# A change to a kernel

A Trainium2 kernel in raw Bass. Each change is traced through the code before it is run; then its result is given, and at the end why.

## The inputs

From the reference program:

~~~python
kernel_name = 'mk_macaron_d2_jaxref_r8_daa5a9'
~~~

The reference program's inputs, by name, type and shape:

~~~text
L0_attn_q: float32 [16, 256, 128]
L0_attn_w_qs: float32 [128, 1024]
L0_attn_w_ks: float32 [128, 1024]
L0_attn_w_vs: float32 [128, 1024]
L0_attn_w_rel_pos_k: float32 [192, 1024]
L0_attn_rel_embed_bias: float32 [1, 8, 1, 128]
L0_attn_rel_pos_bias: float32 [1, 8, 1, 128]
L0_attn_w_out: float32 [1024, 128]
L0_attn_b_out: float32 [128]
L0_ffn_wqkv: float32 [2, 128, 1536]
L0_ffn_q_scale: float32 [2, 64]
L0_ffn_k_scale: float32 [2, 64]
L0_ffn_wo: float32 [2, 512, 128]
L0_ffn_ln_g: float32 [2, 128]
L0_ffn_ln_b: float32 [2, 128]
L0_ffn_w1: float32 [2, 128, 682]
L0_ffn_b1: float32 [2, 682]
L0_ffn_w2: float32 [2, 341, 128]
L0_ffn_b2: float32 [2, 128]
L1_attn_in_w: float32 [128, 512]
L1_attn_in_b: float32 [512]
L1_attn_conv_w: float32 [4, 1, 256]
L1_attn_conv_b: float32 [256]
L1_attn_A: float32 [256, 16]
L1_attn_Dp: float32 [256]
L1_attn_B_w: float32 [256, 16]
L1_attn_B_b: float32 [16]
L1_attn_C_w: float32 [256, 16]
L1_attn_C_b: float32 [16]
L1_attn_dt_w: float32 [256, 256]
L1_attn_dt_b: float32 [256]
L1_attn_out_w: float32 [256, 128]
L1_attn_out_b: float32 [128]
L1_ffn_centroids: float32 [64, 128]
L1_ffn_expert_biases: float32 [64]
L1_ffn_Ws_up: float32 [128, 64]
L1_ffn_Ws_down: float32 [64, 128]
L1_ffn_W_up: float32 [64, 128, 64]
L1_ffn_W_down: float32 [64, 64, 128]
~~~

## The kernel

This version passes the check below. Parts that the changes do not touch are left out, as marked.

~~~python
import math
from contextlib import ExitStack
import numpy as np
import concourse.bass as bass
from concourse import mybir
F32 = mybir.dt.float32
BF16 = mybir.dt.bfloat16
ALU = mybir.AluOpType
ACT = mybir.ActivationFunctionType
AX = mybir.AxisListType.X
BATCH, SEQ, DIM = 16, 256, 128
GROUP_SEQS = 2
TOK = GROUP_SEQS * SEQ
TILES = TOK // 128
GROUPS = BATCH // GROUP_SEQS
DEPTH, LH, LD, WINDOW = 2, 8, 64, 64
INNER = LH * LD
HID = 341
HC = [(c * 128, min(128, HID - c * 128)) for c in range(3)]
AH, AD, REL = 8, 128, 192
EXPERTS, EF, TOP_K = 64, 64, 8
# ... lines 22 to 27 stand in the diff
    def mark(self, instruction):
        instruction.then_inc(self.sem, 1)
        self.n += 1
        return self.n
class Chain(Signal):
    def __init__(self, engine, sem):
        super().__init__(sem)
        self.engine = engine
    def link(self, instruction):
        self.engine.wait_ge(self.sem, self.mark(instruction))
class Buffers:
    pass
def allocate(nc, ctx):
    b = Buffers()
    def sb(name, shape, dt=F32):
# ... lines 43 to 49 left out
    b.minus_half = sb("minus_half", [128, 1])
# ... lines 51 to 62 left out
    b.wqkv = sb("wqkv", [128, DEPTH, 3 * INNER])
# ... lines 64 to 91 left out
def shift_rows(nc, b, cols, src):
    v = nc.vector
    first, last = cols.start, cols.stop
    v.tensor_copy(b.xn[0:64, cols], src[0:64, cols])
    v.memset(b.xn[64:128, first:first + 1], 0.0)
    return v.tensor_copy(b.xn[64:128, first + 1:last], src[64:128, first:last - 1])
def keep_busy(nc, b, spare, n):
    for _ in range(n):
        nc.tensor.matmul(bank(b, spare), b.ident_bf[:], b.mask_bf[:, 0:128].unsqueeze(1).broadcast_to([128, 4, 128]), start=True, stop=True)
def bank(b, i, n=1):
    return b.psum[:, i * 512:(i + n) * 512]
def vec(b, name, n=128):
    at = b.vec_at[name]
    return b.vec_cols[0:n, at:at + 1]
class Carve:
    def __init__(self, b):
        self.b, self.at = b, 0
    def __call__(self, columns, dt=F32):
        words = columns if dt == F32 else columns // 2
        piece = self.b.work[:, self.at:self.at + words]
        self.at += words
        assert self.at <= WORK, self.at
        return piece if dt == F32 else piece.bitcast(dt)
def staged(b):
    carve = Carve(b)
    carve.at = WORK - STAGED
    return (carve(2 * 512).rearrange("p (c n) -> p c n", c=2), carve(2 * AH * AD).rearrange("p (c n) -> p c n", c=2),
            carve(DIM)[0:EXPERTS])
def weights(nc, b, A):
    with ExitStack() as ctx:
        sem = lambda name: ctx.enter_context(nc.semaphore(name))
# ... lines 123 to 125 left out
        rope = carve(4 * 2 * LD).rearrange("p (k s d) -> p k s d", k=4, s=2)
        pos, w_rel, centroids = staged(b)
        qk_scale = carve(2 * DEPTH * LD).rearrange("p (k l d) -> p k l d", k=2, l=DEPTH)
        rows_at, vector_loads = [0], []
        def vectors_of(name, source):
            first, n = rows_at[0], source.shape[0]
            for k in range(n):
                b.vec_at[name, k] = first + k
            vector_loads.append((vec_rows[first:first + n, 0:source.shape[1]], source))
# ... lines 135 to 149 left out
        for c, (at, n) in enumerate(HC):
            vectors_of(("b1_value", c), A["L0_ffn_b1"][:, at:at + n])
            vectors_of(("b1_gate", c), A["L0_ffn_b1"][:, HID + at:HID + at + n])
# ... lines 153 to 162 left out
        for l in range(DEPTH):
# ... lines 164 to 168 left out
            for c, (at, n) in enumerate(HC):
                loads += [(b.w2[0:n, l, c], A["L0_ffn_w2"][l, at:at + n, :])]
# ... lines 171 to 188 left out
        with nc.Block() as block:
# ... lines 190 to 197 left out
            def _(pool):
# ... lines 199 to 201 left out
                pool.memset(b.minus_half[:], -0.5)
# ... lines 203 to 211 left out
            def _(dve):
# ... lines 213 to 220 left out
                for l in range(DEPTH):
                    for qk in range(2):
                        sc = qk_scale[:, qk, l]
                        for s in range(2):
                            nc.vector.tensor_tensor(b.rope_w[:, l, 2 * qk, s], rope[:, 2 * qk, s], sc, ALU.mult)
                            nc.vector.tensor_tensor(b.rope_w[:, l, 2 * qk + 1, s, 0:32], rope[:, 2 * qk + 1, s, 0:32], sc[:, 32:64], ALU.mult)
                            nc.vector.tensor_tensor(b.rope_w[:, l, 2 * qk + 1, s, 32:64], rope[:, 2 * qk + 1, s, 32:64], sc[:, 0:32], ALU.mult)
# ... lines 228 to 250 left out
class Norm:
    def __init__(self, nc, b, sem, buffers=None):
# ... lines 253 to 263 left out
    def vector(self, dve, dst, banks, steps=(0, 1)):
        if 1 in steps:
            dve.wait_ge(self.inverse, 1)
            self.nc.vector.tensor_tensor(dst, self.rstd, bank(self.b, banks[0]), ALU.mult).then_inc(self.done, 1)
    def scalar(self, act, banks, steps=(0, 1)):
# ... lines 269 to 272 left out
        if 1 in steps:
            s.preload_act_table_set("natural_log_exp_and_others")
            act.wait_ge(self.variance, 1)
            s.activation(self.rstd, bank(b, banks[1]), ACT.Ln, bias=b.eps[:]).then_inc(self.logged, 1)
            act.wait_ge(self.logged, 1)
            s.activation(self.rstd, self.rstd, ACT.Exp, scale=-0.5).then_inc(self.inverse, 1)
class Semaphores:
    def __init__(self, nc):
        self.nc, self.ctx, self.held = nc, ExitStack(), []
        with nc.semaphore("lowest") as lowest:
            self.first = lowest.num
    def stage(self, prefix):
        def sem(name):
            self.held.append(self.ctx.enter_context(self.nc.semaphore(f"{prefix}_{name}", num=self.first + len(self.held))))
            return self.held[-1]
        return sem
    def clear(self):
        self.nc.all_engine_barrier(sems_to_clear=range(self.first, self.first + len(self.held)))
# ... lines 291 to 333 left out
class Beside:
    def __init__(self, guest):
        self.guest = guest
        self.at = {"tensor": 0, "scalar": 0, "vector": 0, "gpsimd": 0, "sync": 0}
    def steps(self, part, n, upto):
        first = self.at[part]
        last = max(first, upto) if upto else first + n
        last = min(last, self.guest.STEPS) if self.guest else first
        self.at[part] = last
        return range(first, last)
# ... lines 344 to 355 left out
    def sync(self, sp, upto=None):
        for k in self.steps("sync", 0, upto or self.at["vector"]):
# ... lines 358 to 378 left out
class Experts:
# ... lines 380 to 438 left out
    def scalar(self, act, k):
# ... lines 440 to 442 left out
        elif k == 2:
            act.wait_ge(self.chain, 1)
            nc.scalar.activation(self.prob[:], self.aff[:], ACT.Exp, scale=-1.0).then_inc(self.negated, 1)
        elif self.PRELUDE <= k <= self.PRELUDE + PAIRS:
# ... lines 447 to 451 left out
            nc.scalar.activation(self.tanh_h[p % self.turns][0:rows], bank(b, self.ups[p % self.turns])[0:rows], ACT.Tanh, scale=0.5).then_inc(self.tanh, 1)
    def gpsimd(self, pool, k):
        p = k - self.PRELUDE
        if 0 <= p < PAIRS:
# ... lines 456 to 458 left out
            pool.tensor_tensor(h, h, self.weights[p % self.SLOTS], ALU.mult).then_inc(self.gated, 1)
    def load_weights(self, sp, p):
        slot = p % self.SLOTS
        for n in range(2):
            sp.dma_start(self.weights[slot][n * EF:(n + 1) * EF], self.weight_rows[2 * p + n].partition_broadcast(EF)).then_inc(self.spread[slot], 16)
    def sync(self, sp, k):
        p = k - self.PRELUDE + self.SLOTS - 1
        if k == self.PRELUDE - 1:
# ... lines 467 to 469 left out
            for first in range(self.SLOTS - 1):
                self.load_weights(sp, first)
# ... lines 472 to 475 left out
    def vector(self, dve, k):
        nc, b = self.nc, self.b
        v, E = nc.vector, EXPERTS
        spread_out = lambda ap: ap.unsqueeze(2).broadcast_to([128, TILES, E])
        if k < 2:
            self.norm.vector(dve, self.xn, self.norm_banks, steps=(k,))
        elif k == 2:
            self.steps = steps = Chain(dve, self.chain)
            dve.wait_ge(self.affinity, 1)
            steps.link(v.tensor_tensor(self.biased[:], self.aff[:], b.expert_bias[:].unsqueeze(1).broadcast_to([128, TILES, E]), ALU.add))
# ... lines 486 to 488 left out
            for t in range(TILES):
                ins = v.match_replace(self.rest[:, t, :], self.top[:, t, :], self.biased[:, t, :], NEG)
            steps.link(ins)
            steps.link(v.tensor_tensor(self.chosen[:], self.rest[:], self.biased[:], ALU.not_equal))
        elif k == 3:
            steps, prob = self.steps, self.prob
            dve.wait_ge(self.negated, 1)
            steps.link(v.tensor_scalar(prob[:], prob[:], 1.0, None, ALU.add))
            steps.link(v.reciprocal(prob[:], prob[:]))
            steps.link(v.tensor_tensor(prob[:], prob[:], self.chosen[:], ALU.mult))
            steps.link(v.tensor_reduce(self.total, prob[:], AX, ALU.add))
            steps.link(v.tensor_scalar(self.total, self.total, 1e-8, None, ALU.add))
            steps.link(v.reciprocal(self.inverse, self.total))
            v.tensor_tensor(prob[:], prob[:], spread_out(self.inverse), ALU.mult).then_inc(self.routed, 1)
# ... lines 503 to 505 left out
        elif k <= self.PRELUDE + PAIRS:
# ... lines 507 to 511 left out
            v.scalar_tensor_tensor(out=self.gate_h[p % 3][0:rows], in0=self.tanh_h[p % self.turns][0:rows], scalar=1.0,
                                   in1=bank(b, self.ups[p % self.turns])[0:rows], op0=ALU.add, op1=ALU.mult).then_inc(self.silu, 1)
        elif k == self.STEPS - 1:
            dve.wait_ge(self.down, PAIRS + 1)
            v.scalar_tensor_tensor(out=b.x_late[:], in0=bank(b, self.sum_bank), scalar=0.25, in1=b.x_late[:],
                                   op0=ALU.mult, op1=ALU.add).then_inc(self.done, 1)
def first_and_third(nc, b, sems, name, weight_rows, early, late, load=None, transfers=([], None), carry=None, ahead=None, tail=None):
# ... lines 519 to 522 left out
    if early:
        space = FFN_SPACE if name == "third" or late else 0
        assert carve.at <= space
# ... lines 526 to 529 left out
def second(nc, b, sems, scratch, early, late):
    carve = Carve(b)
    beside = Beside(StateSpace(nc, b, sems.stage("ssm"), carve, scratch[1], alone=not early) if late else None)
    if early:
        attn_stage(nc, b, sems.stage("attn"), scratch[0], beside, carve.at)
    beside.rest(nc)
    sems.clear()
class StateSpace:
# ... lines 538 to 540 left out
    C_SLOTS = 5
    STEPS = PRELUDE + SCANS + 2 + 2
    class Tail:
        def __init__(self, nc, b, sem, bank_at):
            self.nc, self.b, self.bank_at = nc, b, bank_at
            self.steps, self.y_ready, self.out, self.added = sem("gate_steps"), sem("gated_ready"), sem("state_out_ready"), sem("state_out_added")
            carve = Carve(b)
            self.gated, self.x_c = (carve(2 * TOK).rearrange("p (c n) -> p c n", c=2) for _ in range(2))
            self.sums = b.pair[:].rearrange("p (c n) -> p c n", c=2)
# ... lines 550 to 554 left out
        def vector(self, dve):
            b, v = self.b, self.nc.vector
            gating = Chain(dve, self.steps)
            for c in range(2):
                gating.link(v.scalar_tensor_tensor(out=self.x_c[:, c], in0=self.x_c[:, c], scalar=vec(b, ("Dp", c)), in1=self.sums[:, c],
                                                   op0=ALU.mult, op1=ALU.add))
                v.tensor_tensor(self.gated[:, c], self.x_c[:, c], self.gated[:, c], ALU.mult).then_inc(self.y_ready, 1)
        def vector_done(self, dve):
            b = self.b
            dve.wait_ge(self.out, 1)
            self.nc.vector.scalar_tensor_tensor(out=b.x_late[:], in0=bank(b, self.bank_at), scalar=vec(b, ("ssm_out_b", 0)), in1=b.x_late[:],
                                                op0=ALU.add, op1=ALU.add).then_inc(self.added, 1)
        def tensor_done(self, pe):
            pe.wait_ge(self.added, 1)
    def __init__(self, nc, b, sem, carve, c_rows, alone):
# ... lines 570 to 578 left out
        self.spread_b, self.decay, self.driven, self.scanned, self.weighted, self.added = (
            sem("b_spread"), sem("decay_ready"), sem("drive_ready"), sem("scanned"), sem("weighted_ready"), sem("state_added"))
# ... lines 581 to 586 left out
        at = 2 * GROUP_SEQS * width
# ... lines 588 to 594 left out
        self.sums = b.pair[:].rearrange("p (c n) -> p c n", c=2)
# ... lines 596 to 599 left out
    def tensor(self, pe, k):
        nc, b = self.nc, self.b
        spread = lambda out, row: nc.tensor.matmul(out, b.fold32_bf[0:96, row:row + 1].broadcast_to([96, 128]), self.parts[0:96], start=True, stop=True)
# ... lines 603 to 634 left out
    def scalar(self, act, k):
# ... lines 636 to 639 left out
        elif k == 2:
            act.wait_ge(self.padded, 1)
            for c in range(2):
                act.wait_ge(self.projected, c + 1)
                nc.scalar.activation(self.z[:, c, :, 1:1 + SEQ], bank(b, self.BANKS[c]).rearrange("p (s n) -> p s n", s=GROUP_SEQS), ACT.Identity,
                                     bias=vec(b, ("in_b", c))).then_inc(self.z_ready, 1)
            for c in range(2):
                act.wait_ge(self.projected, c + 3)
                nc.scalar.activation(self.gate[:, c], bank(b, self.BANKS[2 + c]), ACT.Silu, bias=vec(b, ("in_b", 2 + c))).then_inc(self.gate_ready, 1)
        elif k == 3:
            for c in range(2):
                act.wait_ge(self.conv_ready, c + 1)
                nc.scalar.activation(self.x_c[:, c], self.conv[:, c], ACT.Silu, bias=vec(b, ("conv_b", c))).then_inc(self.x_ready, 1)
        elif k == 4:
# ... lines 654 to 656 left out
            nc.scalar.activation(self.e, self.e, ACT.Exp, scale=-1.0).then_inc(self.exped, 1)
# ... lines 658 to 662 left out
        elif 0 <= j < self.SCANS:
# ... lines 664 to 667 left out
            nc.scalar.activation(self.decays[j % 2], self.dt[:, j % 2], ACT.Exp, scale=b.A[:, j % 2, j // 2:j // 2 + 1]).then_inc(self.decay, 1)
    def load_c(self, queue, n):
        slot = n % self.C_SLOTS
        if n >= self.C_SLOTS:
            queue.wait_ge(self.weighted, n - self.C_SLOTS + 1)
        queue.dma_start(self.c_sb[slot], self.c_rows[n].partition_broadcast(128)).then_inc(self.c_loaded[slot], 16)
# ... lines 674 to 683 left out
    def weight(self, queue, engine, n):
# ... lines 685 to 687 left out
        engine.tensor_tensor(states, states, self.c_sb[n % self.C_SLOTS].unsqueeze(1).broadcast_to([128, 2, TOK]), ALU.mult).then_inc(self.weighted, 1)
    def gpsimd(self, pool, k):
# ... lines 690 to 693 left out
        elif k == 5:
            pool.memset(self.sums, 0.0).then_inc(self.added, 1)
        elif 3 <= j <= self.SCANS + 1 and j % 2 == 1:
# ... lines 697 to 700 left out
            pool.wait_ge(self.added, n + 1)
            pool.tensor_tensor(self.sums, self.sums, self.state_pairs[n % 2], ALU.add).then_inc(self.added, 1)
    def vector(self, dve, k):
# ... lines 704 to 708 left out
        elif k == 3:
            steps = Chain(dve, self.conv_steps)
            for c in range(2):
# ... lines 712 to 714 left out
                steps.link(v.tensor_scalar(dst, self.z[:, c, :, 0:SEQ], tap(0), None, ALU.mult))
                for n in range(1, CONV):
                    ins = v.scalar_tensor_tensor(out=dst, in0=self.z[:, c, :, n:n + SEQ], scalar=tap(n), in1=dst, op0=ALU.mult, op1=ALU.add)
# ... lines 718 to 721 left out
        elif k == 4:
            bc, rest, high, mid, parts = self.bc, self.rest, self.high, self.mid, self.parts
            split = Chain(dve, self.split_steps)
            dve.wait_ge(self.mixed, 1)
            s = slice(0, 2 * STATES)
            split.link(v.tensor_scalar(bc[s], bank(b, self.BANKS[0])[s], vec(b, ("bc_b", 0), 2 * STATES), None, ALU.add))
            split.link(v.tensor_copy(high[s], bc[s]))
            split.link(v.tensor_tensor(rest[s], bc[s], high[s], ALU.subtract))
            split.link(v.tensor_copy(mid[s], rest[s]))
# ... lines 731 to 734 left out
            for c in range(2):
                ins = v.tensor_scalar(self.dt[:, c], bank(b, self.BANKS[1 - c]), vec(b, ("dt_b", c)), None, ALU.add)
            ins.then_inc(self.dt_in, 1)
        elif k == 5:
            softplus = Chain(dve, self.softplus_steps)
            dve.wait_ge(self.exped, 1)
            v.tensor_scalar(self.w, self.e, 1.0, None, ALU.add).then_inc(self.plus_one, 1)
            dve.wait_ge(self.plus_one, 1)
            softplus.link(v.scalar_tensor_tensor(out=self.e, in0=self.w, scalar=-1.0, in1=self.e, op0=ALU.add, op1=ALU.subtract))
            softplus.link(v.scalar_tensor_tensor(out=self.dt, in0=self.dt, scalar=0.0, in1=self.e, op0=ALU.max, op1=ALU.subtract))
            dve.wait_ge(self.logged, 1)
            v.tensor_tensor(self.dt, self.dt, self.u, ALU.add).then_inc(self.dt_ready, 1)
            dve.wait_ge(self.dt_ready, 1)
            v.tensor_tensor(self.u, self.dt, self.x_c, ALU.mult).then_inc(self.u_ready, 1)
        elif 0 <= j <= self.SCANS + 1:
            if j == 0:
                dve.wait_ge(self.u_ready, 1)
            if 1 <= j <= self.SCANS:
# ... lines 753 to 755 left out
                if i >= 4 and i % 2 == 0:
                    dve.wait_ge(self.added, i // 2)
                drive = bank(b, self.BANKS[i % 2])
                for q in range(GROUP_SEQS):
                    at = slice(q * SEQ, (q + 1) * SEQ)
                    ins = v.tensor_tensor_scan(self.states[i % 4][:, at], self.decays[i % 2][:, at], drive[:, at], 0.0, ALU.mult, ALU.add)
                ins.then_inc(self.scanned, 1)
            if j < self.SCANS:
                dve.wait_ge(self.spread_b, j + 1)
                drive = bank(b, self.BANKS[j % 2])
                v.tensor_tensor(drive, self.u[:, j % 2], drive, ALU.mult).then_inc(self.driven, 1)
            if self.alone and j >= 3 and j % 2 == 1:
                self.weight(dve, v, (j - 3) // 2)
        elif k == self.STEPS - 2 and self.alone:
            dve.wait_ge(self.added, 1 + STATES)
            dve.wait_ge(self.gate_ready, 2)
            gated = Chain(dve, self.gate_steps)
            for c in range(2):
                gated.link(v.scalar_tensor_tensor(out=self.conv[:, c], in0=self.x_c[:, c], scalar=vec(b, ("Dp", c)), in1=self.sums[:, c],
                                                  op0=ALU.mult, op1=ALU.add))
                v.tensor_tensor(self.conv[:, c], self.conv[:, c], self.gate[:, c], ALU.mult).then_inc(self.y_ready, 1)
        elif k == self.STEPS - 1 and self.alone:
            dve.wait_ge(self.out, 1)
            v.scalar_tensor_tensor(out=b.x_late[:], in0=bank(b, self.BANKS[0]), scalar=vec(b, ("ssm_out_b", 0)), in1=b.x_late[:], op0=ALU.add, op1=ALU.add)
def attn_stage(nc, b, sem, scratch, beside, space):
    norm = Norm(nc, b, sem)
    after = Norm(nc, b, lambda name: sem(f"after_{name}"), (b.rstd[:], b.rstd[:]))
# ... lines 783 to 786 left out
    s_ready, summed, exped, inverted, normed = (sem("scores_ready"), sem("scores_summed"), sem("scores_exped"),
# ... lines 788 to 790 left out
    carve.at = space
    v_sb = carve(TILES * AH * AD).rearrange("p (t n) -> p t n", t=TILES)
    two = lambda n: [carve(n) for _ in range(2)]
    q_e, q_p, k_t = two(TOK), carve(TOK), two(TOK)
    pos = carve(TILES * SEQ).rearrange("p (t k) -> p t k", t=TILES)
    probs = [t.rearrange("p (t k) -> p t k", t=TILES) for t in two(TILES * SEQ)]
# ... lines 797 to 799 left out
    neg_max, sums, inv = (carve(2 * TILES).rearrange("p (a t) -> p a t", a=2) for _ in range(3))
    half = AH * AD // 2
# ... lines 802 to 806 left out
    def shifted(slot):
        return bass.AP(tensor=scratch.tensor, offset=slot * TILES * 128 * 384 + 127,
                       ap=[[383, 128], [128 * 384, TILES], [1, SEQ]])
    with nc.Block() as block:
        @block.tensor
        def _(pe):
# ... lines 813 to 817 left out
            for n in range(2 * TILES):
                if n >= 4:
                    pe.wait_ge(v_copied, n - 3)
                t, side = n // 2, n % 2
                nc.tensor.matmul(bank(b, n % 4), b.xn[:, t * 128:(t + 1) * 128], b.wv[:, side * half:(side + 1) * half],
# ... lines 823 to 825 left out
            def heads(h):
# ... lines 827 to 843 left out
            def distances(h, tiles):
# ... lines 845 to 847 left out
                for t in tiles:
                    if t == 3:
                        pe.wait_ge(p_copied, TILES * h + 1)
                    first = 128 if t % 2 == 0 else 0
                    nc.tensor.matmul(bank(b, DIST_BANKS[t])[:, 0:384], q_p[:, t * 128:(t + 1) * 128],
                                     b.rel_k[:, h, first:first + 384], start=True, stop=True).then_inc(p_ready, 1)
            def scores(h):
                pe.wait_ge(k_copied, h + 1)
                for s in range(GROUP_SEQS):
                    for t in range(2):
                        at = (2 * s + t) * 128
                        ins = nc.tensor.matmul(bank(b, SCORE_BANKS[s])[:, t * SEQ:(t + 1) * SEQ], q_e[h % 2][:, at:at + 128],
                                               k_t[h % 2][:, s * SEQ:(s + 1) * SEQ], start=True, stop=True)
                    ins.then_inc(s_ready, 1)
# ... lines 862 to 873 left out
            for i in range(ROUNDS):
                if 1 <= i <= AH:
                    scores(i - 1)
# ... lines 877 to 883 left out
                if i >= 2:
                    heads(i - 2)
# ... lines 886 to 896 left out
        def _(sp):
            for h in range(AH):
                slot = h % 2
# ... lines 900 to 902 left out
                sp.dma_start(scratch[slot].rearrange("t p k -> p t k"), dist).then_inc(p_stored, 16)
# ... lines 904 to 906 left out
                sp.dma_start(pos, shifted(slot)).then_inc(p_loaded, 16)
# ... lines 908 to 915 left out
        def _(act):
# ... lines 917 to 920 left out
            for n in range(2 * TILES):
# ... lines 922 to 924 left out
                nc.scalar.copy(v_sb[:, n // 2, n % 2 * half:(n % 2 + 1) * half], bank(b, n % 4)).then_inc(v_copied, 1)
            def queries_keys(h):
# ... lines 927 to 929 left out
                if h >= 2:
                    act.wait_ge(s_ready, GROUP_SEQS * (h - 1))
                scale = AD ** -0.5
                nc.scalar.activation(q_p, bank(b, 6), ACT.Identity, bias=vec(b, ("rel_pos", h)), scale=scale)
                nc.scalar.activation(q_e[h % 2], bank(b, 6), ACT.Identity, bias=vec(b, ("rel_embed", h)), scale=scale).then_inc(q_biased, 1)
# ... lines 935 to 942 left out
            def exps(h):
                for s in range(GROUP_SEQS):
                    act.wait_ge(summed, GROUP_SEQS * h + s + 1)
                    for t in range(2 * s, 2 * s + 2):
                        ins = nc.scalar.activation(probs[h % 2][:, t, :], probs[h % 2][:, t, :], ACT.Exp, scale=-1.0, bias=neg_max[:, h % 2, t:t + 1],
                                                   accum_out=sums[:, h % 2, t:t + 1])
                    ins.then_inc(exped, 1)
            def normalise(h):
                act.wait_ge(inverted, h + 1)
                for s in range(GROUP_SEQS):
                    for t in range(2 * s, 2 * s + 2):
                        ins = nc.scalar.activation(probs[h % 2][:, t, :], probs[h % 2][:, t, :], ACT.Identity, scale=inv[:, h % 2, t:t + 1])
# ... lines 955 to 979 left out
        def _(dve):
# ... lines 981 to 985 left out
            def negated_sums_and_minima(h):
# ... lines 987 to 989 left out
                for s in range(GROUP_SEQS):
                    n = GROUP_SEQS * h + s
                    dve.wait_ge(s_ready, n + 1)
                    for t in range(2 * s, 2 * s + 2):
                        ins = v.tensor_tensor_reduce(probs[h % 2][:, t, :], bank(b, SCORE_BANKS[s])[:, t % 2 * SEQ:(t % 2 + 1) * SEQ],
                                                     pos[:, t, :], -1.0, -NEG, ALU.add, ALU.min, neg_max[:, h % 2, t:t + 1])
# ... lines 996 to 1001 left out
            for i in range(ROUNDS):
# ... lines 1003 to 1008 left out
                if 1 <= i <= AH:
                    dve.wait_ge(exped, GROUP_SEQS * i)
                    v.reciprocal(inv[:, (i - 1) % 2], sums[:, (i - 1) % 2]).then_inc(inverted, 1)
                beside.vector(dve, upto=min(so_far(i, 3), PRELUDE + StateSpace.SCANS + 2))
            dve.wait_ge(projected, AH)
            v.scalar_tensor_tensor(out=b.x[:], in0=bank(b, 3), scalar=vec(b, ("b_out", 0)), in1=b.x[:],
                                   op0=ALU.add, op1=ALU.add).then_inc(x_done, 1)
# ... lines 1016 to 1044 left out
class Ahead:
# ... lines 1046 to 1052 left out
    def entry_tensor(self, pe, now, r):
        nc, b = self.nc, self.b
        if r == 0:
            pe.wait_ge(self.rows_in, 16)
            pe.wait_ge(now.p_copied, 2 * now.GROUPS)
# ... lines 1058 to 1110 left out
    def sync(self, sp):
        if self.dst is not None:
            sp.wait_ge(self.copied, 1)
            sp.dma_start(self.dst[bass.ds(self.g * TOK, TOK), :].rearrange("(t p) d -> p t d", p=128), self.b.rows[:]).then_inc(self.rows_out, 16)
    def sync_done(self, sp):
        if self.dst is not None:
            sp.wait_ge(self.rows_out, 16)
class LocalFfn:
    PASSES = DEPTH * GROUP_SEQS
    GROUPS = 6
    def __init__(self, nc, b, sem, space, carry=None, ahead=None, entered=False, tail=None):
        self.nc, self.b = nc, b
        self.carry, self.ahead, self.entered, self.tail = carry, ahead, entered, tail
        if entered:
            self.restored = sem("stream_restored")
# ... lines 1126 to 1133 stand in the diff
        self.o_copied_a, self.o_copied_v, self.mixed = sem("heads_copied_scalar"), sem("heads_copied_vector"), sem("mixed")
        self.y_ready, self.mixed_shifted, self.centred, self.h_squared = sem("y_ready"), sem("mixed_shifted"), sem("centred"), sem("hidden_squared")
        self.variance, self.logged, self.inverse, self.normed, self.affine = (
            sem("variance_ready"), sem("log_variance_ready"), sem("rstd_ready"), sem("normed"), sem("affine_done"))
        self.hidden, self.gelu, self.gated, self.out, self.y_done = sem("hidden_ready"), sem("gelu_ready"), sem("gated"), sem("down_ready"), sem("pass_done")
        carve = Carve(b)
        carve.at = space
        two = lambda n: [carve(n) for _ in range(2)]
        self.q_t, self.k_t = ([t.rearrange("p (j n) -> p j n", j=4) for t in two(4 * SEQ)] for _ in range(2))
        self.v_sb = [t.rearrange("p (t n) -> p t n", t=2) for t in two(2 * INNER)]
        self.raw, self.cosine, self.sine = two(2 * INNER), two(2 * INNER), two(2 * INNER)
        self.probs_near, self.probs_wide = two(512), two(512)
# ... lines 1146 to 1152 stand in the diff
    @staticmethod
    def mix_banks(i):
        return (4, 5) if i % 2 == 0 else (0, 1)
    def shifted_before(self, i):
        return i + 1 - (GROUP_SEQS if self.entered else 0)
    def project_tensor(self, pe, i, k):
        nc, b = self.nc, self.b
        l, cols = self.where(i)
        i -= self.first
        if k == 0 and self.shifted_before(i) > 0:
            pe.wait_ge(self.rows_shifted, self.shifted_before(i))
        for n in (2 * k, 2 * k + 1):
            out = bank(b, 4 + n % 2)
            if 10 * i + n >= 2:
                pe.wait_ge(self.evicted, 10 * i + n - 1)
            if k < 3:
                t, part = n // 3, n % 3
                at = cols.start + t * 128
                nc.tensor.matmul(out, b.xn[:, at:at + 128], b.wqkv[:, l, part * INNER:(part + 1) * INNER],
                                 start=True, stop=True).then_inc(self.projected, 1)
            else:
                t, part = k - 3, 1 - n % 2
                pe.wait_ge((self.q_rotated, self.k_rotated)[part], 2 * i + t + 1)
                for j in range(4):
                    at = part * INNER + j * 128
                    ins = nc.tensor.transpose(out[:, j * 128:(j + 1) * 128], self.cosine[t][:, at:at + 128], b.ident[:])
                ins.then_inc(self.projected, 1)
    def project_scalar(self, act, i, k):
        s, b = self.nc.scalar, self.b
        odd = i % 2
        i -= self.first
        raw, tile = self.raw, 2 * i
        for n in (2 * k, 2 * k + 1):
            src = bank(b, 4 + n % 2)
            act.wait_ge(self.projected, 10 * i + n + 1)
            if k < 3:
# ... lines 1189 to 1191 left out
                else:
                    if part == 0 and i >= 1:
                        act.wait_ge(self.q_rotated, tile - 1 + t)
                        act.wait_ge(self.k_rotated, tile - 1 + t)
                    s.copy(raw[t][:, part * INNER:(part + 1) * INNER], src).then_inc(self.evicted, 1)
                if part == 1:
                    act.wait_ge(self.evicted, 10 * i + n + 1)
                    s.activation(self.sine[t], raw[t], ACT.Square).then_inc(self.squared, 1)
            else:
                dst = (self.k_t, self.q_t)[n % 2][odd]
                s.copy(dst[:, :, (k - 3) * 128:(k - 2) * 128], src.rearrange("p (j n) -> p j n", j=4)).then_inc(self.evicted, 1)
    def rotary(self, l, t, k):
        v, b = self.nc.vector, self.b
        r8, c8, s8 = (x[t][:, k * INNER:(k + 1) * INNER].rearrange("p (h d) -> p h d", d=LD) for x in (self.raw, self.cosine, self.sine))
        table = lambda n, x0, x1: b.rope_w[:, l, n, t, x0:x1].unsqueeze(1).broadcast_to([128, LH, x1 - x0])
        v.tensor_tensor(c8, r8, table(2 * k, 0, LD), ALU.mult)
        v.tensor_tensor(s8[:, :, 0:32], r8[:, :, 32:64], table(2 * k + 1, 0, 32), ALU.mult)
        return v.tensor_tensor(s8[:, :, 32:64], r8[:, :, 0:32], table(2 * k + 1, 32, 64), ALU.mult)
    def project_vector(self, dve, i, step):
        v = self.nc.vector
        l, t = i // GROUP_SEQS, step // 2
        i -= self.first
        tile, lens = 2 * i + t, self.lens[t]
# ... lines 1215 to 1221 stand in the diff
            v.tensor_scalar(lens, lens, 1e-24, None, ALU.max).then_inc(self.clipped, 1)
            self.rotary(l, t, 0).then_inc(self.split, 1)
        else:
            self.rotary(l, t, 1).then_inc(self.k_split, 1)
            dve.wait_ge(self.k_split, tile + 1)
# ... lines 1227 to 1247 stand in the diff
        keys = SEQ - n if t else 0
        if m == 0:
            if i >= self.first:
                pe.wait_ge(self.evicted, 10 * (i - self.first + 1))
            if i == 2:
                pe.wait_ge(self.y_done, 2)
        if 6 * i + m >= 2:
            pe.wait_ge(self.exped, 6 * i + m)
        mask = b.mask_bf[:, 0:128] if t == 0 else b.mask_bf[:, 128:320]
        for side in range(2):
            nc.tensor.matmul(self.scores(m + side), b.ident_bf[:], mask.unsqueeze(1).broadcast_to([128, len(heads), n]), start=True, stop=False)
        for x, head in enumerate(heads):
            for side in range(2):
                rows = slice(64 * side, 64 * side + 64)
                ins = nc.tensor.matmul(self.scores(m + side)[:, x], self.q_t[i % 2][rows, head // 2, t * 128:(t + 1) * 128],
                                       self.k_t[i % 2][rows, head // 2, keys:keys + n], start=False, stop=x == len(heads) - 1)
                if x == len(heads) - 1:
                    ins.then_inc(self.s_ready, 1)
    def group(self, m):
        if m < 2:
            return 0, range(m, LH, 2), 128
        first = m % 2 + (m - 2) // 2 * 4
        return 1, (first, first + 2), 192
    @staticmethod
    def slot(m):
        return 4 * m if m < 2 else 2 * m - 4
    def scores(self, m):
        _, heads, n = self.group(m)
        return bank(self.b, m % 2)[:, 0:len(heads) * n].rearrange("p (h k) -> p h k", k=n)
# ... lines 1277 to 1287 left out
    def values(self, pe, i, m):
        nc, b = self.nc, self.b
        t, heads, _ = self.group(m)
# ... lines 1291 to 1293 left out
        for n in range(4):
            head, c = heads[n // (1 + t)], n % (1 + t)
            ins = nc.tensor.matmul(bank(b, 3)[:, head * LD:(head + 1) * LD], self.probs_t[m % 2][:, n * 128:(n + 1) * 128],
                                   self.v_sb[i % 2][:, c, head * LD:(head + 1) * LD], start=c == 0, stop=c == t)
        ins.then_inc(self.o_ready, 1)
    def attend_tensor(self, pe, i, r):
        if r == 0:
            self.pair_scores(pe, i, 0)
        else:
            m = r - 1
            if m < self.GROUPS:
                self.turn_probs(pe, i, m)
            if m in (1, 3):
                self.pair_scores(pe, i, m + 1)
            if 1 <= m <= self.GROUPS:
                self.values(pe, i, m - 1)
    def copy_probs(self, queue, copy, i, m):
        group = self.GROUPS * i + m
        queue.wait_ge(self.p_turned, group + 1)
        if group >= 2:
            queue.wait_ge(self.o_ready, group - 1)
        copy(self.probs_t[m % 2], bank(self.b, 2)).then_inc(self.p_copied, 1)
# ... lines 1316 to 1322 stand in the diff
            act.wait_ge(self.p_turned, group - (3 if t else 5))
        out = self.probs_of(m).rearrange("p (h k) -> p h k", h=len(heads))
# ... lines 1325 to 1331 stand in the diff
            if i == 0:
                act.wait_ge(self.zeroed, 1)
            self.exps(act, i, 0)
        elif r <= self.GROUPS:
            m = r - 1
            if m in (0, 2, 4):
                self.exps(act, i, m + 1)
            if i % 2 == 0:
                self.copy_probs(act, self.nc.scalar.copy, i, m)
# ... lines 1341 to 1350 stand in the diff
        dve.wait_ge(self.o_ready, self.GROUPS * i + (2, 6)[t])
        v.reciprocal(sums, sums).then_inc(self.inverted, 1)
        dve.wait_ge(self.inverted, tile + 1)
        if i >= 1:
            dve.wait_ge(self.o_turned, tile - 1)
        v.tensor_tensor(self.heads[:, t].rearrange("p (h d) -> p h d", d=LD), bank(self.b, 3).rearrange("p (h d) -> p h d", d=LD),
                        sums.unsqueeze(2).broadcast_to([128, LH, LD]), ALU.mult).then_inc(self.scaled, 1)
# ... lines 1358 to 1371 stand in the diff
                self.scale_heads(dve, i, 1)
    def mix_tensor(self, pe, i, k):
        nc, b = self.nc, self.b
        l, cols = self.where(i)
        one, two = (bank(b, n) for n in self.mix_banks(i))
        if k == 0:
            if i % 2 == 0:
                pe.wait_ge(self.evicted, 10 * (i - self.first + 2))
            else:
                pe.wait_ge(self.exped, self.GROUPS * (i + 1))
            for t in range(2):
                pe.wait_ge(self.scaled, 2 * i + t + 1)
                for j in range(4):
                    ins = nc.tensor.transpose((one, two)[t][:, j * 128:(j + 1) * 128], self.heads[:, t, j * 128:(j + 1) * 128], b.ident[:])
                ins.then_inc(self.o_turned, 1)
# ... lines 1387 to 1392 left out
        elif k == 2:
            pe.wait_ge(self.mixed_shifted, i + 1)
            nc.tensor.matmul(two[:, 0:SEQ], b.centre_w[:], b.xn[:, cols], start=True, stop=True).then_inc(self.centred, 1)
# ... lines 1396 to 1398 left out
        elif k <= 5:
            pe.wait_ge(self.affine, i + 1)
            for c in ((0, 1), (2,))[k - 4]:
                at, rows = HC[c]
                if c == 2:
                    pe.wait_ge(self.gated, 3 * i + 1)
                for side, first in enumerate((at + HID, at)):
                    ins = nc.tensor.matmul((one, two)[c % 2][0:rows, side * SEQ:(side + 1) * SEQ], b.w1[:, l, first:first + rows], b.sq[:, cols],
                                           start=True, stop=True)
                ins.then_inc(self.hidden, 1)
        else:
            pe.wait_ge(self.gated, 3 * i + 2)
            for c in range(3):
# ... lines 1412 to 1414 left out
                ins = nc.tensor.matmul(two[:, 0:SEQ], b.w2[0:rows, l, c], self.k_t[i % 2][0:rows, c], start=c == 0, stop=c == 2)
            ins.then_inc(self.out, 1)
    def mix_scalar(self, act, i, k):
        s, b = self.nc.scalar, self.b
        l, cols = self.where(i)
        one, two = (bank(b, n) for n in self.mix_banks(i))
# ... lines 1421 to 1423 left out
        elif k == 2:
            act.wait_ge(self.centred, i + 1)
            s.activation(b.sq[:, cols], two[:, 0:SEQ], ACT.Square).then_inc(self.h_squared, 1)
        elif k == 3:
            s.preload_act_table_set("natural_log_exp_and_others")
            act.wait_ge(self.variance, i + 1)
            s.activation(b.rstd[:, cols], one[:, 0:SEQ], ACT.Ln, bias=b.eps[:]).then_inc(self.logged, 1)
            act.wait_ge(self.logged, i + 1)
            s.activation(b.rstd[:, cols], b.rstd[:, cols], ACT.Exp, scale=-0.5).then_inc(self.inverse, 1)
            if i % 2 == 1:
                s.preload_act_table_set("gelu_and_others")
        elif k in (4, 5):
            for c in ((0, 1), (2,))[k - 4]:
                rows = HC[c][1]
                act.wait_ge(self.hidden, 3 * i + c + 1)
                s.activation(self.q_t[i % 2][0:rows, c], (one, two)[c % 2][0:rows, 0:SEQ], ACT.Gelu,
                             bias=vec(b, (("b1_gate", c), l), rows)).then_inc(self.gelu, 1)
    def shift(self, dve, cols, src=None):
        return shift_rows(self.nc, self.b, cols, self.b.y if src is None else src)
    def mix_vector(self, dve, i, k):
        v, b = self.nc.vector, self.b
        l, cols = self.where(i)
        one, two = (bank(b, n) for n in self.mix_banks(i))
        y = b.y[:, cols]
        if k == 0:
            dve.wait_ge(self.o_turned, 2 * i + 2)
            v.tensor_copy(self.o_t[:, :, 128:256], two.rearrange("p (j n) -> p j n", j=4)).then_inc(self.o_copied_v, 1)
        elif k == 1:
# ... lines 1452 to 1456 left out
            v.tensor_tensor(y, y, one[:, 0:SEQ], ALU.add).then_inc(self.y_ready, 1)
            dve.wait_ge(self.y_ready, i + 1)
            self.shift(dve, cols).then_inc(self.mixed_shifted, 1)
        elif k == 3:
            dve.wait_ge(self.inverse, i + 1)
            v.tensor_tensor(b.xn[:, cols], b.rstd[:, cols], two[:, 0:SEQ], ALU.mult).then_inc(self.normed, 1)
            dve.wait_ge(self.normed, i + 1)
            v.tensor_scalar(b.sq[:, cols], b.xn[:, cols], vec(b, ("ln_g", l)), vec(b, ("ln_b", l)), ALU.mult, ALU.add).then_inc(self.affine, 1)
        elif k in (4, 5):
            for c in ((0, 1), (2,))[k - 4]:
                rows = HC[c][1]
                dve.wait_ge(self.gelu, 3 * i + c + 1)
                v.scalar_tensor_tensor(out=self.k_t[i % 2][0:rows, c], in0=(one, two)[c % 2][0:rows, SEQ:2 * SEQ], scalar=vec(b, (("b1_value", c), l), rows),
                                       in1=self.q_t[i % 2][0:rows, c], op0=ALU.add, op1=ALU.mult).then_inc(self.gated, 1)
        elif k == 6:
            dve.wait_ge(self.out, i + 1)
            v.scalar_tensor_tensor(out=y, in0=two[:, 0:SEQ], scalar=vec(b, ("b2", l)), in1=y, op0=ALU.add, op1=ALU.add).then_inc(self.y_done, 1)
# ... lines 1474 to 1476 left out
            else:
                v.scalar_tensor_tensor(out=b.x[:, cols], in0=y, scalar=0.5, in1=b.x[:, cols], op0=ALU.mult, op1=ALU.add)
# ... lines 1479 to 1486 left out
    def due(self, slot, r):
        shares = self.CARRIED if self.carry else self.AHEAD
        n = shares[slot]
        if slot == 0:
            return n.get(r, 0)
        return (r + 1) * n // self.ROUNDS - r * n // self.ROUNDS
    def run(self, beside, transfers):
        due, R, carry, ahead = self.due, range(self.ROUNDS), self.carry, self.ahead
        def project(queue, step, i, r, at):
            if r in at:
                step(queue, i, at[r])
        with self.nc.Block() as block:
# ... lines 1499 to 1579 left out
            def _(pool):
                for wide in self.probs_wide:
                    ins = pool.memset(wide.rearrange("p (h k) -> p h k", h=2)[:, :, 0:64], 0.0)
# ... lines 1583 to 1611 left out
            def _(dve):
                if carry:
                    self.shift(dve, self.where(1)[1], self.b.cent).then_inc(self.rows_shifted, 1)
                    carry.vector(dve)
                else:
                    if not self.entered:
                        for i in range(GROUP_SEQS):
                            self.shift(dve, self.where(i)[1]).then_inc(self.rows_shifted, 1)
# ... lines 1620 to 1667 left out
def build_program(nc, A, out):
    with ExitStack() as ctx:
# ... lines 1670 to 1675 left out
        def first(g, late, store):
            carry = lambda sem: Carry(nc, b, sem, dst if store else None, g - 2)
            first_and_third(nc, b, sems, "first", A["weight_rows"], True, late, carry=carry)
# ... lines 1679 to 1683 left out
        first_and_third(nc, b, sems, "first", A["weight_rows"], True, False, lambda beside: load_tokens(nc, b, sems.stage("load"), src, 0, beside),
                        transfers=(later, later_loaded))
        rest_of_weights(nc, b, sems.stage("rest"), later_loaded, len(later))
        middle_and_third(0, True, False, True)
        first(1, True, False)
        with nc.Fori(1, GROUPS - 1) as g:
            middle_and_third(g, True, True, True)
            first(g + 1, True, True)
        middle_and_third(GROUPS - 1, True, True, False)
        store_tokens(nc, b, sems.stage("store"), dst, GROUPS - 2, True)
        sems.clear()
        first_and_third(nc, b, sems, "first", A["weight_rows"], False, True)
        middle_and_third(GROUPS, False, True, False)
        store_tokens(nc, b, sems.stage("store"), dst, GROUPS - 1, False)
        sems.clear()
def constants():
    f = np.float32
    p = np.arange(128)
# ... lines 1702 to 1708 stand in the diff
    freqs = np.concatenate([t[:, None] * inv_freq[None, :]] * 2, axis=1).astype(f)
    base = ((half + f(0.4 * LD)) / f(1.4 * LD)).astype(f)
    power = ((t - SEQ // 2) / f(WINDOW // 2)).astype(f)
    scale = np.concatenate([base[None, :] ** power[:, None]] * 2, axis=1).astype(f)
    sign = np.where(np.arange(LD) < LD // 2, -1.0, 1.0).astype(f)
    cos, sin = np.cos(freqs), np.sin(freqs) * sign
    rope = np.stack([cos * scale * 8, sin * scale * 8, cos / scale, sin / scale]).astype(f)
    rope = rope.reshape(4, 2, 128, LD).transpose(2, 0, 1, 3)
    dist = np.arange(-SEQ + 1, SEQ, dtype=np.float64)
    n = REL // 6
    absd = np.abs(dist)[:, None]
    half_life = 2.0 ** np.linspace(3.0, math.log(SEQ) / math.log(2.0), n)
    feat_exp = np.exp(-math.log(2.0) / half_life[None, :] * absd)
    widths = 2.0 ** np.arange(1, n + 1) - 1.0
    feat_cm = (widths[None, :] > absd).astype(np.float64)
    stddev = SEQ / (2.0 * n)
    mean = np.linspace(SEQ / n, float(SEQ), n)[None, :]
    conc, rate = (mean / stddev) ** 2, mean / stddev ** 2
    log_d = np.log(np.maximum(absd, 1e-300))
    log_norm = np.array([[math.lgamma(c) for c in conc[0]]]) - conc * np.log(rate)
    probs = np.where(absd > 0, np.exp((conc - 1.0) * log_d - rate * absd - log_norm), 0.0) + 1e-8
    feat_gamma = probs / probs.max(axis=-1, keepdims=True)
    emb = np.concatenate([feat_exp, feat_cm, feat_gamma], axis=-1)
    emb = np.concatenate([emb, np.sign(dist)[:, None] * emb], axis=-1)
    pos = np.zeros((REL, 2 * SEQ), f)
    pos[:, 0:2 * SEQ - 1] = emb.T
    return {"const_ident": np.eye(128, dtype=f), "const_fold32": fold32, "const_mask": mask,
            "const_rope": np.ascontiguousarray(rope), "const_pos": pos}
def kernel(**inputs):
# ... lines 1738 to 1741 left out
    for name, a in {**inputs, **constants()}.items():
        a = np.ascontiguousarray(a)
# ... lines 1744 to 1752 left out
~~~

## The check

Each version is built for the chip and then run in the instruction-level simulator with its race detector on. The run must end, and the outputs must be finite and agree with the reference within bounds. A version can fail by a data race, a semaphore race, a deadlock, NaN or inf, wrong values, a read of memory that it has not written, or a refusal by the build. The simulator fills memory that was never written with NaN and refuses most reads of bytes that still belong to an earlier tile.

## Change 1, to the kernel above

~~~diff
--- before.py
+++ after.py
@@ -22,6 +22,7 @@
 PAIRS = EXPERTS // 2
 CH, STATES, CONV = 256, 16, 4
 NEG = -3.0e38
+MASKED = -1.0e30
 class Signal:
     def __init__(self, sem):
         self.sem, self.n = sem, 0
@@ -1126,8 +1127,9 @@
         self.first = 1 if carry else 0
         self.rows_shifted, self.projected, self.evicted = sem("rows_shifted"), sem("projected"), sem("projections_evicted")
         self.squared, self.summed, self.clipped, self.inv_norm = sem("qk_squared"), sem("squares_summed"), sem("sums_clipped"), sem("inverse_norms")
-        self.split, self.k_split, self.added, self.k_added, self.q_rotated, self.k_rotated = (
-            sem("query_parts_ready"), sem("key_parts_ready"), sem("query_parts_added"), sem("key_parts_added"), sem("queries_rotated"), sem("keys_rotated"))
+        self.inv_lengths, self.peaked = sem("inverse_query_lengths"), sem("scores_peaked")
+        self.split, self.k_split, self.k_added, self.q_rotated, self.k_rotated = (
+            sem("query_parts_ready"), sem("key_parts_ready"), sem("key_parts_added"), sem("queries_rotated"), sem("keys_rotated"))
         self.zeroed, self.s_ready, self.maxed, self.exped = sem("weights_zeroed"), sem("scores_ready"), sem("scores_maxed"), sem("scores_exped")
         self.p_turned, self.p_copied = sem("probs_turned"), sem("probs_copied")
         self.o_ready, self.inverted, self.scaled, self.o_turned = sem("heads_ready"), sem("sums_inverted"), sem("heads_scaled"), sem("heads_turned")
@@ -1146,7 +1148,7 @@
         self.probs_t = two(512)
         self.heads = carve(2 * INNER).rearrange("p (t n) -> p t n", t=2)
         self.o_t = carve(4 * SEQ).rearrange("p (j n) -> p j n", j=4)
-        self.lens, self.neg_max, self.sums = two(16), two(16), two(16)
+        self.lens, self.neg_max, self.sums, self.inv_q = two(16), two(16), two(16), two(16)
     @staticmethod
     def where(i):
         return i // GROUP_SEQS, slice(i % GROUP_SEQS * SEQ, (i % GROUP_SEQS + 1) * SEQ)
@@ -1215,7 +1217,7 @@
         if step % 2 == 0:
             dve.wait_ge(self.squared, tile + 1)
             if i >= 1:
-                dve.wait_ge(self.q_rotated, tile - 1)
+                dve.wait_ge(self.inv_lengths, tile - 1)
                 dve.wait_ge(self.projected, 10 * (i - 1) + 8 + 2 * t)
             v.tensor_reduce(lens, self.sine[t].rearrange("p (h d) -> p h d", d=LD), AX, ALU.add).then_inc(self.summed, 1)
             dve.wait_ge(self.summed, tile + 1)
@@ -1227,21 +1229,18 @@
             keys = self.cosine[t][:, INNER:2 * INNER]
             v.tensor_tensor(keys, keys, self.sine[t][:, INNER:2 * INNER], ALU.add).then_inc(self.k_added, 1)
             dve.wait_ge(self.k_added, tile + 1)
-            dve.wait_ge(self.inv_norm, 2 * tile + 1)
+            dve.wait_ge(self.inv_norm, tile + 1)
             keys = keys.rearrange("p (h d) -> p h d", d=LD)
             v.tensor_tensor(keys, keys, lens[:, LH:].unsqueeze(2).broadcast_to([128, LH, LD]), ALU.mult).then_inc(self.k_rotated, 1)
     def project_gpsimd(self, pool, i, t):
         b, tile = self.b, 2 * (i - self.first) + t
         lens, queries, sine = self.lens[t], self.cosine[t][:, 0:INNER], self.sine[t]
+        power = b.minus_half[:].broadcast_to([128, LH])
         pool.wait_ge(self.clipped, tile + 1)
-        for half in (lens[:, LH:], lens[:, 0:LH]):
-            pool.tensor_tensor(half, half, b.minus_half[:].broadcast_to([128, LH]), ALU.pow).then_inc(self.inv_norm, 1)
+        pool.tensor_tensor(lens[:, LH:], lens[:, LH:], power, ALU.pow).then_inc(self.inv_norm, 1)
         pool.wait_ge(self.split, tile + 1)
-        pool.tensor_tensor(queries, queries, sine[:, 0:INNER], ALU.add).then_inc(self.added, 1)
-        pool.wait_ge(self.added, tile + 1)
-        pool.wait_ge(self.inv_norm, 2 * tile + 2)
-        queries = queries.rearrange("p (h d) -> p h d", d=LD)
-        pool.tensor_tensor(queries, queries, lens[:, 0:LH].unsqueeze(2).broadcast_to([128, LH, LD]), ALU.mult).then_inc(self.q_rotated, 1)
+        pool.tensor_tensor(queries, queries, sine[:, 0:INNER], ALU.add).then_inc(self.q_rotated, 1)
+        pool.tensor_tensor(self.inv_q[i % 2][:, t * LH:(t + 1) * LH], lens[:, 0:LH], power, ALU.pow).then_inc(self.inv_lengths, 1)
     def pair_scores(self, pe, i, m):
         nc, b = self.nc, self.b
         t, heads, n = self.group(m)
@@ -1316,7 +1315,7 @@
     def exps(self, act, i, m):
         t, heads, n = self.group(m)
         group = self.GROUPS * i + m
-        act.wait_ge(self.maxed, group + 1)
+        act.wait_ge(self.maxed, group // 2 + 1)
         if t and m >= 4:
             act.wait_ge(self.p_turned, group - 1)
         elif i >= 1:
@@ -1325,7 +1324,7 @@
         for x, head in enumerate(heads):
             at, slot = 8 * t + head, 8 * t + self.slot(m) + x
             ins = self.nc.scalar.activation(out[:, x, -n:] if t else out[:, x], self.scores(m)[:, x], ACT.Exp,
-                                            bias=self.neg_max[i % 2][:, slot:slot + 1], accum_out=self.sums[i % 2][:, at:at + 1])
+                                            scale=self.inv_q[i % 2][:, at:at + 1], bias=self.neg_max[i % 2][:, slot:slot + 1], accum_out=self.sums[i % 2][:, at:at + 1])
         ins.then_inc(self.exped, 1)
     def attend_scalar(self, act, i, r):
         if r == 0:
@@ -1341,10 +1340,18 @@
             if m in (1, 3):
                 self.exps(act, i, m + 1)
     def maxima(self, dve, i, m):
-        t, heads, n = self.group(m)
-        at = 8 * t + self.slot(m)
-        dve.wait_ge(self.s_ready, self.GROUPS * i + m + 1)
-        self.nc.vector.tensor_reduce(self.neg_max[i % 2][:, at:at + len(heads)], self.scores(m), AX, ALU.max, negate=True).then_inc(self.maxed, 1)
+        v, half = self.nc.vector, self.GROUPS * i // 2 + m // 2
+        at, n = (8 if m else 0) + self.slot(m), len(self.group(m)[1])
+        for side in range(2):
+            dve.wait_ge(self.s_ready, self.GROUPS * i + m + side + 1)
+            ins = v.tensor_reduce(self.neg_max[i % 2][:, at + side * n:at + (side + 1) * n], self.scores(m + side), AX, ALU.max, negate=True)
+        ins.then_inc(self.peaked, 1)
+        dve.wait_ge(self.peaked, half + 1)
+        if i >= self.first:
+            dve.wait_ge(self.inv_lengths, 2 * (i - self.first) + (2 if m else 1))
+        maxima, lengths = (x[i % 2][:, at:at + 2 * n] for x in (self.neg_max, self.inv_q))
+        v.tensor_tensor(maxima.rearrange("p (s x) -> p s x", s=2), maxima.rearrange("p (s x) -> p s x", s=2),
+                        lengths.rearrange("p (x s) -> p s x", s=2), ALU.mult).then_inc(self.maxed, 1)
     def scale_heads(self, dve, i, t):
         v, tile = self.nc.vector, 2 * i + t
         sums = self.sums[i % 2][:, 8 * t:8 * t + 8]
@@ -1358,14 +1365,12 @@
     def attend_vector(self, dve, i, r):
         if r == 0:
             self.maxima(dve, i, 0)
-            self.maxima(dve, i, 1)
         else:
             m = r - 1
             if i % 2 == 1 and m < self.GROUPS:
                 self.copy_probs(dve, self.nc.vector.tensor_copy, i, m)
             if m in (1, 3):
                 self.maxima(dve, i, m + 1)
-                self.maxima(dve, i, m + 2)
             if m == 2:
                 self.scale_heads(dve, i, 0)
             if m == self.GROUPS:
@@ -1702,7 +1707,7 @@
     fold32 = (p[:, None] % 32 == np.arange(32)[None, :]).astype(f)
     near = p[:, None] - np.arange(128)[None, :]
     wide = p[:, None] + 64 - np.arange(192)[None, :]
-    mask = np.concatenate([np.where((d >= 0) & (d <= WINDOW), 0.0, NEG) for d in (near, wide)], axis=1).astype(f)
+    mask = np.concatenate([np.where((d >= 0) & (d <= WINDOW), 0.0, MASKED) for d in (near, wide)], axis=1).astype(f)
     half = np.arange(0, LD, 2, dtype=f)
     inv_freq = (f(1.0) / f(10000.0) ** (half / f(LD))).astype(f)
     t = np.arange(SEQ, dtype=f)
~~~

### Trace

1. The hunks in order.
   - `MASKED = -1.0e30` is new.
   - `LocalFfn` gains semaphores `inv_lengths` and `peaked` and drops `added`.
   - It also gains the buffer `inv_q`, two pieces of 16 columns.
   - `project_vector` waits on `inv_lengths` at `tile - 1`, and on `inv_norm` at `tile + 1`.
   - `project_gpsimd` only adds the query parts, and puts the inverse query length in `inv_q`.
   - `exps` waits on `maxed` at `group // 2 + 1` and takes `scale=self.inv_q...`.
   - `maxima` handles two groups (banks 0 and 1), then multiplies `neg_max` by `inv_q`.
   - `attend_vector` calls `maxima` for m = 0, 2, 4 only.
   - The mask constant uses `MASKED`.

2. Algebra. Before, the queries were scaled by 1/|q| ahead of the matmul. Now the raw score S = q·k + mask goes to `Exp` with scale inv_q and bias `neg_max`, which is -max(S)·inv_q. An ACTIVATE computes func(scale·in + bias), so the result is exp(inv_q·(S − max S)). inv_q belongs to the query token, and query tokens are the score partitions, so one value per partition is right. The value is the same as before up to rounding.

3. Is the masked value safe once scaled? With -3e38, any inv_q above about 1.13 would overflow. With -1e30, even inv_q = 1e3 gives -1e33, and exp yields 0. The clip at 1e-24 permits inv_q up to 1e12, but only for a query of zero length. The bf16 range holds 1e30. Each row keeps its diagonal key, so max S is an ordinary number.

4. Do the column orders agree? `neg_max` is in slot order and `inv_q` in head order.
   - m=0: `at`=0, n=4. Side 0 holds heads 0,2,4,6 in slots 0..3, and side 1 holds heads 1,3,5,7 in slots 4..7. The "(s x)" view at [s,x] is slot 4s+x, and the "(x s)" view of lengths is head 2x+s. They match.
   - m=2: `at`=8+0, n=2. Heads (0,2) are in slots 8,9 and (1,3) in slots 10,11. Lengths 8..11 at 2x+s match.
   - m=4: `at`=8+4=12. Heads (4,6) and (5,7) match likewise.
   - `exps` reads `inv_q` at 8t+head and bias at 8t+slot+x. The Pool writes t*8..t*8+7. All agree.

5. Counts of `peaked` and `maxed`. `half` = 3i + m//2, so the waits are 3i+1, 3i+2, 3i+3, one increment per pair. `exps` at i=0 waits for 1,1,2,2,3,3. At i=1 group 6 waits for 4, and at i=3 group 23 waits for 12. Three increments per pass over four passes give 12.

6. Same-engine hazard inside `maxima`: the multiply reads both reduce outputs. `ins.then_inc(self.peaked, 1)` is on the second reduce, and VectorE is a strict FIFO queue with a pipeline flush between ops, so its completion covers the first. The wait on `peaked` closes the stale read named by the Trainium skill's VectorE page.

7. PSUM banks. The reduces wait for `s_ready` 6i+m+1 and 6i+m+2. ACT enters bank 0 only after `maxed`, hence after both reduces. PE re-enters both banks in `pair_scores` after `exped` at 6i+m, which follows those exps. No two engines share a bank at one time.

8. Could joining the two maxima deadlock? `pair_scores` issues both sides without waiting for anything in between, and for m=2 needs only `exped` 6i+2, from groups 0 and 1. ACT runs group 0 at r=0 and group 1 at m=0, both depending on the first pair only. On odd passes `copy_probs` for m=1 comes before `maxima(2)` on DVE, and `turn_probs` m=1 precedes `pair_scores(2)` on PE. No circle.

9. Pool counts. `inv_norm` is now one per tile: relative tile 0 waits for 1, tile 7 for 8. `inv_lengths` is also one per tile. `maxima` waits for 2(i−first)+1 for the near rows and +2 for the wide rows, which are tile counts for t=0 and t=1. Their producer needs `clipped` and `split`, already incremented by DVE before the scores can exist, since the scores need the evicted transposes.

10. Reuse of `lens`. For tile T the previous use is T−2, whose last Pool read is the pow into `inv_q`. `inv_lengths` at T−1 covers it. DVE's own read of the key half was incremented as `k_rotated`, which PE awaited before the `projected` at 10(i−1)+8+2t that DVE waits for.

11. Reuse of `cosine` and `sine`, now that the direct DVE wait on `q_rotated` is gone. DVE waits for `projected` at 10(i−1)+8+2t. PE issued those transposes only after `q_rotated`, so the Pool add and the PE read are both finished. ACT still waits for `q_rotated` and `k_rotated` at tile−1+t before raw and sine are rewritten. The Pool add itself is the last reader of `sine`, so the earlier increment is sound.

12. `inv_q[i % 2]` against exps of pass i−2. In those rounds PE waited on `exped`. Later projections go PE `projected`, ACT `squared`, DVE `clipped`, Pool, so the write follows the reads. The read of pass i is ordered too: DVE waits for `inv_lengths`, then increments `maxed`, which ACT awaits.

13. Carried pass. With `self.first` = 1, pass 0 skips the `inv_lengths` wait and reads `inv_q[0]` left by the stage before. "third" and a late "first" both use `FFN_SPACE`, so the address is equal, just as `q_t[0]` and `k_t[0]` are retained. The caller that projects ahead lies in left-out lines. If it goes through `project_gpsimd` for an even pass, it writes `inv_q[0]`. The last pow is unawaited inside that stage, but stage ends already order unsignalled work: StateSpace's final write of `b.x_late` has no increment. `sems.clear()` is an all-engine barrier.

14. Legality. The pow is SBUF to SBUF on Pool with [128,8] operands, and no PSUM is touched. A pointer scale beside a pointer bias is what ACTIVATE takes. The DVE multiply has fp32 operands in SBUF starting at partition 0. Growth is 32 words per partition and one semaphore net. The total against `WORK` cannot be formed from the printed lines.

15. Weighing. No fault follows from the printed lines. The riskiest new access is ACT's read of `inv_q[0]` in a carried pass. The equal `FFN_SPACE` and the barrier close its address and order, while the writer's call is unseen. In ordinary passes `dve.wait_ge(self.inv_lengths, ...)` before `maxed` closes it. The forecast is that the version passes.

Verdict before the run: it passes the check (chance of passing: 85 in 100).

### Result

The version passed the check. It also gave the right result on a Trainium2 chip.

## Why change 1 passed

A near version produced NaN or inf:

~~~text
NonfiniteError: dt.float32@psum_set+640:[[4096, 128], [1, 128]]_scaled_and_biased has 127 nonfinite elements, 0.775146484375%
~~~

From that version to this one:

~~~diff
--- before.py
+++ after.py
@@ -23,4 +23,5 @@
 CH, STATES, CONV = 256, 16, 4
 NEG = -3.0e38
+MASKED = -1.0e30
 class Signal:
     def __init__(self, sem):
@@ -1707,5 +1708,5 @@
     near = p[:, None] - np.arange(128)[None, :]
     wide = p[:, None] + 64 - np.arange(192)[None, :]
-    mask = np.concatenate([np.where((d >= 0) & (d <= WINDOW), 0.0, NEG) for d in (near, wide)], axis=1).astype(f)
+    mask = np.concatenate([np.where((d >= 0) & (d <= WINDOW), 0.0, MASKED) for d in (near, wide)], axis=1).astype(f)
     half = np.arange(0, LD, 2, dtype=f)
     inv_freq = (f(1.0) / f(10000.0) ** (half / f(LD))).astype(f)
~~~

The easiest place to break was the mask. Queries now reach the scores unnormalised, and `exps` applies `scale=self.inv_q[i % 2][:, at:at + 1]` to a bank that already holds the mask. The ScalarE page gives `func(scale * in + bias)`, so the masked entry is multiplied too. With `NEG = -3.0e38`, an inverse length above 3.403e38 / 3.0e38, about 1.134, takes it past the fp32 range. Before the change this activation had no `scale` operand and the entry stayed finite.

`MASKED = -1.0e30` leaves room up to an inverse length of about 3.4e8, and exp still gives 0.

The near version's message names `_scaled_and_biased`, the value inside the activation. Offset 640 is 512 + 128: bank 1, second block of 128 columns, which is x = 1 of group 1, head 3. The count is 127 of 128 × 128 = 16384. In the `near` mask, row 0 shows only key 0 and hides 127, so the rows blamed are likely the single query row 0, with an inverse length above 1.134. The only lines that differ are the mask constant and its use.

The simulator's finite check decides the near version's failure. The ScalarE page says exp turns −Inf into 0 on the chip, so there it is likely harmless (not run). The maxima stay finite because each row keeps its diagonal key.

The trace in hindsight. Step 3 decided it: it found the 1.13 limit for -3e38 and the headroom of -1e30. The near run shows an overflow with -3e38, and the pass shows that -1e30 is enough for these inputs. It also says 1e12 arises "only for a query of zero length"; the 1e-24 clip gives 1e12 for any length up to 1e-12, and -1e30 already overflows above about 3.4e8.

Step 11 is false in "The Pool add itself is the last reader of `sine`": DVE reads the key half in the `k_added` line. The `k_rotated` wait on ACT covers that reader.

Step 13 rested on left-out lines and on an analogy with an unsignalled write. The pass settles the carried `inv_q[0]` and the unformed space sum of step 14 for this build. Step 12 leaned on the left-out round order.

To carry over. When a normalising factor moves from before a masked matmul to the activation's scale, multiply the mask constant by the largest factor the data can give and check that it stays within fp32. Check also that the maxima are scaled by the same factor in the same column order.
